# A change to a kernel

A Trainium2 kernel in Tile. Each change is traced through the code before it is run; then its result is given, and at the end why.

## The inputs

From the reference program:

~~~python
kernel_name = 'mk_gnn_resnorm_d1_gnn_r8_82d4e1'
~~~

The reference program's inputs, by name, type and shape:

~~~text
x: float32 [12500, 128]
src: int32 [200000]
dst: int32 [200000]
edge_attr_42: float32 [200000, 42]
edge_weight: float32 [200000]
node_vec: float32 [12500]
L0_gnn_w_rel1: float32 [10, 128, 128]
L0_gnn_root1: float32 [128, 128]
L0_gnn_b1: float32 [128]
L0_gnn_w_rel2: float32 [10, 128, 128]
L0_gnn_root2: float32 [128, 128]
L0_gnn_b2: float32 [128]
~~~

## The kernel

This version passes the check below. Parts that the changes do not touch are left out, as marked.

~~~python
from contextlib import ExitStack
import concourse.bass as bass
import concourse.tile as tile
from concourse import bass_isa, mybir
from concourse.bass import ds
from concourse.masks import make_identity
from concourse._compat import with_exitstack
F32 = mybir.dt.float32
BF16 = mybir.dt.bfloat16
I32 = mybir.dt.int32
AF = mybir.ActivationFunctionType
ALU = mybir.AluOpType
AX = mybir.AxisListType
PSUM = bass.MemoryType.PSUM
# ... lines 15 to 17 left out
P = 128
NREL = 10
EMB = 16
RS = 32
WN = 12
KW = NREL * WN
WZ = 48
WMAX = 120
SPREAD = 128
G = 16
QB = 4
# ... lines 29 to 39 left out
YB = 512
RN = 2 * YB
RW = RN + WMAX
RT = 11
# ... lines 44 to 49 left out
READY = 6
LOW = 1 << 13
TOPN = (1 << 14) - 1
OFF = 80
W = 128
# ... lines 55 to 57 left out
@with_exitstack
def rgcn_resnorm_kernel(ctx: ExitStack, tc: tile.TileContext, x, src, dst, attr, w_rel1, root1, b1,
                        w_rel2, root2, b2, out):
    nc = tc.nc
    N, C = x.shape
    E = src.shape[0]
    D = attr.shape[1]
    CE = CT * P
    NT = -(-E // P)
    NCH = -(-NT // CT)
    parts = [(t, min(QB, NT - t)) for t in range(0, NT, QB)]
    NPT = len(parts)
# ... lines 70 to 78 stand in the diff
        if k == NBLK - 1:
            return NT
        f = starts[k + 1] / N
        t = int((E * f + 5 * (E * f * (1 - f)) ** 0.5) / P) + 2
        if t >= NT:
            return NT
        return min(a + n for a, n in parts if a + n >= t)
    HALF = NT * P - E
    STEP = P * N // E
    assert STEP * E == P * N and C == P and E % GT == 0 and 0 < HALF < P and NT % CT and parts[-1][1] > 1
    assert all(s % P == 0 for s in starts)
    assert all(done_after(k) * STEP + OFF < starts[k] + RN for k in range(NBLK) if done_after(k) < NT)
    assert all(N <= starts[k] + RN for k in range(NBLK) if done_after(k) == NT)
    def finished_in(k):
        return -(-done_after(k) // QB) - 1 + BEHIND
    K0, K1 = KSEEN
    NR = (NT - QB * (finished_in(K0) + READY)) // RT
    T0 = NT - RT * NR
    ER = RT * P
    assert NR <= P and T0 <= 2 * CT and ER < 2048 and 2048 * LOW <= 1 << 24
    epochs = []
    for k in range(K0, K1 + 1):
        r = max(0, -(-(QB * (finished_in(k) + READY) - T0) // RT))
        assert r < NR and (not epochs or epochs[-1][1] < r)
        epochs.append((k, r))
    rows_of = [(k, r, (epochs + [(0, NR)])[i + 1][1]) for i, (k, r) in enumerate(epochs)]
    first_seen = {k: T0 + RT * r for k, r in epochs}
    def table_of(t):
        e = max(i for i, (_, r) in enumerate(epochs) if T0 + RT * r <= t)
        return e % 2
    groups, mean, var = [], [], []
    for k, a, b in rows_of:
        f = starts[k + 1] / N
        groups.append((a, b, min(ER, int(ER * (1 - f) + 4.25 * (ER * f * (1 - f)) ** 0.5) + 1), ER * (1 - f),
                       SIGMAS ** 2 * ER * f * (1 - f)))
        mean += [ER * (1 - f)] * (b - a)
        var += [ER * f * (1 - f)] * (b - a)
    cap_of = [cap for a, b, cap, *_ in groups for _ in range(a, b)]
    def extents(a, b, base):
        to, at = [], base
        for r in range(a, b):
            m, d = sum(mean[a:r]), (SIGMAS ** 2 * sum(var[a:r])) ** 0.5
            e, g = sum(mean[a:r + 1]), (SIGMAS ** 2 * sum(var[a:r + 1])) ** 0.5
            to.append((max(base, int(base + m - d) - 1), int(base + e + g) + 3))
        return to
    def row_width(r):
        f = 1 - starts[max(k for k, a in epochs if a <= r) + 1] / N
# ... lines 126 to 132 left out
    sections, slots, extent = [], 0, [{}, {}]
    for l, (a, last) in enumerate(((0, SPLIT), (SPLIT, NR))):
# ... lines 135 to 146 left out
        slots = -(-slots // P) * P
# ... lines 148 to 160 left out
    const = ctx.enter_context(tc.tile_pool(name="const", bufs=1))
    dram = ctx.enter_context(tc.tile_pool(name="dram", bufs=1, space=DRAM))
    fin = ctx.enter_context(tc.tile_pool(name="fin", bufs=1))
    small = ctx.enter_context(tc.tile_pool(name="small", bufs=2))
    ps_f = ctx.enter_context(tc.tile_pool(name="ps_f", bufs=2, space=PSUM))
# ... lines 166 to 173 left out
    keep = fast.enter_context(tc.tile_pool(name="keep", bufs=1))
    rows_ = fast.enter_context(tc.tile_pool(name="rows", bufs=2))
    gpool = fast.enter_context(tc.tile_pool(name="gpool", bufs=GB))
    dpool = fast.enter_context(tc.tile_pool(name="dpool", bufs=OB))
# ... lines 178 to 180 left out
    prep = first_layer.enter_context(tc.tile_pool(name="prep", bufs=1))
# ... lines 182 to 187 left out
    cc = keep.tile([P, 2, NREL, RW], F32, name="cc")
    def chunk_rows(c):
        return min(CT, NT - c * CT)
    def rows_from(to, a, c, left, n):
        p = chunk_rows(c)
        last = c == NCH - 1
# ... lines 194 to 209 left out
    def turned(t, c, shift=0):
# ... lines 211 to 213 left out
        pt = ps_f.tile([P, YB], F32, name="pf")
        nc.tensor.transpose(pt[:, :p], t[:p], ident[:p, :p])
        return pt, t0, p
    def to_edges(to, at, c):
        pt, t0, p = at
# ... lines 219 to 233 left out
    columns = const.tile([P, W], F32, name="columns")
    nc.gpsimd.iota(columns, pattern=[[1, W]], base=0, channel_multiplier=0,
                   allow_small_or_imprecise_dtypes=True)
# ... lines 237 to 245 left out
    place = const.tile([P, 1], F32, name="place")
    nc.gpsimd.iota(place, pattern=[[0, 1]], base=0, channel_multiplier=1, allow_small_or_imprecise_dtypes=True)
    low = const.tile([P, 1], F32, name="low")
    nc.gpsimd.iota(low, pattern=[[0, 1]], base=16 * (STEP * T0 - OFF), channel_multiplier=16 * STEP * RT,
                   allow_small_or_imprecise_dtypes=True)
# ... lines 251 to 253 left out
    at = [0]
# ... lines 255 to 261 left out
    identb = const.tile([P, P], BF16, name="identb")
# ... lines 263 to 276 left out
    flag_i = const.tile([1, 1], I32, name="flag_i")
    b_i = keep.tile([NCH, CT], I32, name="b_i")
# ... lines 279 to 283 left out
    def places():
        off = keep.tile([NCH, CT], F32, name="off")
        early(0, nc.vector.tensor_tensor(off, b_i, even, op=ALU.subtract))
        b_f = keep.tile([NCH, CT], F32, name="b_f")
        lows = keep.tile([NCH, CT], F32, name="lows")
        early(0, nc.vector.memset(lows, 0.0))
        for size in (YB, P):
            for k in range(NBLK - 1):
                if done_after(k) < NT and starts[k + 1] - starts[k] == size:
                    early(0, nc.vector.scalar_tensor_tensor(lows, even, STEP * done_after(k) - 0.5, lows,
                                                            op0=ALU.is_gt, op1=ALU.add))
            if size == YB:
                early(0, nc.vector.tensor_scalar(lows, lows, float(YB // P), None, op0=ALU.mult))
        early(0, nc.vector.tensor_scalar(lows, lows, float(P), None, op0=ALU.mult))
        early(0, nc.vector.tensor_scalar(b_f, off, float(OFF), -float(OFF), op0=ALU.min, op1=ALU.max))
        early(0, nc.vector.tensor_tensor(b_f, b_f, even, op=ALU.add))
        early(0, nc.vector.tensor_tensor(b_f, b_f, lows, op=ALU.max))
        early(0, nc.vector.tensor_tensor(lows, b_i, lows, op=ALU.is_lt))
        early(0, nc.vector.tensor_scalar(b_i, b_f, 0.0, float(N - 1), op0=ALU.max, op1=ALU.min))
        early(0, nc.vector.tensor_scalar(b_i, b_i, RN - 1, None, op0=ALU.bitwise_and))
        nc.vector.tensor_tensor(off, off, off, op=ALU.mult)
        nc.vector.tensor_scalar(off, off, float(OFF) ** 2 + 0.5, None, op0=ALU.is_gt)
        nc.vector.tensor_tensor(off, off, lows, op=ALU.max)
        worst = keep.tile([NCH, 1], F32, name="worst")
        nc.vector.tensor_reduce(worst, off, axis=AX.X, op=ALU.max)
        nc.vector.tensor_tensor(fl[:NCH], fl[:NCH], worst, op=ALU.max)
    seen_below = keep.tile([P, 1], F32, name="seen_below")
    rooms = keep.tile([P, 3], F32, name="rooms")
    some = keep.tile([P, 1], F32, name="some")
    def more(to, r, by):
        nc.vector.tensor_scalar(some, place, r - 0.5, float(by), op0=ALU.is_gt, op1=ALU.mult)
        nc.vector.tensor_tensor(to, to, some, op=ALU.add)
    def row_limits():
        nc.vector.memset(seen_below, float(starts[K0 + 1]))
        for i in range(3):
            nc.vector.memset(rooms[:, i:i + 1], float(groups[0][2 + i]))
        was_k, was = starts[K0 + 1], groups[0]
        for (k, r, _), now in zip(rows_of[1:], groups[1:]):
            more(seen_below, r, starts[k + 1] - was_k)
            for i in range(3):
                more(rooms[:, i:i + 1], r, now[2 + i] - was[2 + i])
# ... lines 325 to 330 stand in the diff
            nc.vector.tensor_scalar(u[:, c:c + 1], place, float(c * P), None, op0=ALU.add)
        low_of = [-(-extent[r >= SPLIT][r][1] // P) for r in range(NR - 1)]
        low_of[SPLIT - 1] = UX
        high_of = [extent[r >= SPLIT][r][0] // P for r in range(1, NR)]
        for to, first in zip(reach_of, (low_of, high_of)):
            nc.vector.memset(to, 0.0)
            for i, t in enumerate(first):
# ... lines 338 to 343 stand in the diff
        nc.vector.tensor_scalar(b, b, float(N - 1), -1.0, op0=ALU.min, op1=ALU.mult)
        nc.vector.tensor_scalar(b, b, float(TOPN), None, op0=ALU.add)
        yield 1
    wsb, rsb, bsb = [], [], []
    def weights_in():
        for l, (wr, ro, bi) in enumerate(((w_rel1, root1, b1), (w_rel2, root2, b2))):
            t = const.tile([P, NREL, C], F32, name=f"w{l}")
            later(nc.sync.dma_start(t, wr.rearrange("r d o -> d r o")))
            wsb.append(t)
            t = const.tile([P, C], F32, name=f"root{l}")
            later(nc.sync.dma_start(t, ro))
# ... lines 355 to 358 left out
    def argmax(c, ty, v, p, n, pool, ri, top):
        early(c, nc.vector.tensor_reduce(top[:p], v, axis=AX.X, op=ALU.max))
        eq = pool.tile([P, n, NREL], F32, name="eq")
        nc.vector.tensor_tensor(eq[:p], v, top[:p, :, None].to_broadcast([p, n, NREL]), op=ALU.is_equal)
        nc.vector.tensor_tensor(eq[:p], eq[:p], ri[:p, None, :].to_broadcast([p, n, NREL]), op=ALU.mult)
        nc.vector.tensor_reduce(top[:p], eq[:p], axis=AX.X, op=ALU.max)
        nc.vector.tensor_scalar(ty, top[:p], -1.0, float(NREL), op0=ALU.mult, op1=ALU.add)
# ... lines 366 to 375 left out
    def types_in(c):
        p = chunk_rows(c)
        last = c == NCH - 1
        d_i = prep.tile([P, P + L + 1], I32, name="d_i")
        if last:
# ... lines 381 to 393 left out
    def types_out(c, got):
        p = chunk_rows(c)
        last = c == NCH - 1
        n = p - 1 if last else p
        d_i, ty, _ = got
# ... lines 399 to 413 left out
    def checked(c, d_f):
        p = chunk_rows(c)
        bad = prep.tile([P, P], F32, name="bad")
        far = prep.tile([P, P], F32, name="far")
# ... lines 418 to 452 left out
            pc = ps_f.tile([P, 4, P], F32, name="pf")
# ... lines 454 to 475 left out
    def prepared(c):
# ... lines 477 to 493 left out
        at = keys_turned(c, got, d_f)
# ... lines 495 to 500 left out
        yield 1
        for d in range(1, L + 1, DB):
            eq = same(c, kh, d)
            yield 1
            pc = summed_up(c, eq, d, pc)
            yield 1
        yield LAND - 1
        held = [pc]
        del pc
        at = weights_turned(c, held)
        yield LAND
        weights_out(c, at)
    def block(k):
        n0, n = ranges[-1][k]
        return n0, n, [(t, min(P, n - t * P)) for t in range(-(-n // P))]
    def rows_dma(sb, dr, k, store):
        n0, n, _ = block(k)
        full = n // P
        pairs = []
        if full:
            pairs.append((sb[:, :full], dr[n0:n0 + full * P, :].rearrange("(t p) c -> p t c", p=P)))
        if n % P:
            pairs.append((sb[:n % P, full], dr[n0 + full * P:n0 + n, :]))
        for a, b in pairs:
            nc.sync.dma_start(b, a) if store else nc.sync.dma_start(a, b)
    zero = const.tile([P, YB], F32, name="zero")
    def rows_in(k):
        last = "e" if k == len(ranges[-1]) - 1 else ""
        xb = fin.tile([P, len(block(k)[2]) if last else 4, C], F32, name="xb" + last)
        rows_dma(xb, x, k, False)
        return xb
    def features_in(k, l, xb):
        n0, n, subs = block(k)
        last = "e" if k == len(ranges[-1]) - 1 else ""
        fT = fin.tile([P, (len(subs) if last else 4) * P], F32, name="fT" + last)
        if l:
            nc.sync.dma_start(fT[:, :n], hT[:, n0:n0 + n])
            return fT
        pt = ps_f.tile([P, YB], F32, name="pf")
        for t, h in subs:
            nc.tensor.transpose(pt[:, t * P:t * P + h], xb[:h, t, :], ident[:h, :h])
        nc.scalar.activation(fT[:, :n], pt[:, :n], AF.Copy)
        return fT
    def summed(fT, k, l):
        n0, n, subs = block(k)
        po = ps_f.tile([P, YB], F32, name="pf")
        nc.tensor.matmul(po[:, :n], rsb[l], fT[:, :n], start=True, stop=False)
        nc.tensor.matmul(po[:, :n], ident, acc[:, n0:n0 + n], start=False, stop=True)
        return shifted(po, k, l)
    def shifted(po, k, l):
        n = block(k)[1]
        a = fin.tile([P, YB], F32, name="a")
        nc.scalar.activation(a[:, :n], po[:, :n], AF.Identity if l else AF.Relu, bias=bsb[l])
        return a
    def block_rows(a, k, l):
        n0, n, subs = block(k)
        pr = ps_f.tile([P, 4, C], F32, name="pf")
        for t, h in subs:
            nc.tensor.transpose(pr[:h, t, :], a[:, t * P:t * P + h], ident)
        if not l:
            nc.sync.dma_start(hT[:, n0:n0 + n], a[:, :n])
            hb = fin.tile([P, 4, C], F32, name="hb")
            for p, s in spans(k):
                nc.scalar.activation(hb[:p, s], pr[:p, s], AF.Copy)
            rows_dma(hb, hD, k, True)
        return pr
    def spans(k):
        n = block(k)[1]
        return [(p, slice(a, b)) for p, a, b in ((P, 0, n // P), (n % P, n // P, -(-n // P))) if p and b > a]
    def normed(k, xb, pr):
        v = fin.tile([P, 4, C], F32, name="v")
        mv = small.tile([P, 4, 2], F32, name="mv")
        rstd = small.tile([P, 4], F32, name="rstd")
        _, n, subs = block(k)
# ... lines 575 to 583 left out
        o = fin.tile([P, 4, C], F32, name="o")
        for t, h in subs:
            nc.vector.tensor_scalar(o[:h, t, :], v[:h, t, :], mv[:h, t, 0:1], rstd[:h, t:t + 1],
                                    op0=ALU.subtract, op1=ALU.mult)
        rows_dma(o, out, k, True)
    HELD = "clamped to a node on the chip"
    def cleared(l, k, h):
        n0, n, _ = block(k)
        o = n0 % RN
        H = NREL // 2
        nc.scalar.activation(cc[:, l, h * H:(h + 1) * H, o:o + n], zero[:, None, :n].to_broadcast([P, H, n]), AF.Copy)
    def folded(ls, k, w):
        if block(k)[0] % RN or not k:
            return
        s, e = cc[:, ls, :, :w], cc[:, ls, :, RN:RN + w]
        nc.vector.tensor_tensor(s, s, e, op=ALU.add)
        nc.vector.memset(e, 0.0)
    def projected(k, l, last, po=None, more=True, ring=None):
        n0, n, _ = block(k)
        o = n0 % RN
        if po is None:
            po = ps_f.tile([P, YB], F32, name="pf")
# ... lines 606 to 611 stand in the diff
    def stored(hb, b, k):
        rows_dma(hb, XH[b][:, C:], k, True)
    def gathered(g, j, table, idx, n):
        nc.gpsimd.indirect_dma_start(out=g[:, j * C:(j + n) * C], out_offset=None, in_=table,
                                     in_offset=bass.IndirectOffsetOnAxis(ap=idx, axis=0))
    def weighted(oh, j, m, w):
        s = oh[:, j * m:(j + 1) * m]
        nc.scalar.activation(s, s, AF.Copy, scale=w)
    def ones(keys, cols, n, w):
        oh = dpool.tile([P, YB], F32, name="oh")
        m = NREL * w
        o = oh[:, :n * m]
        if w == WN:
            nc.vector.tensor_tensor(o.rearrange("p (t m) -> p t m", m=m), cols[:, None, :m].to_broadcast([P, n, m]),
                                    keys[:, :, None].to_broadcast([P, n, m]), op=ALU.is_equal)
        else:
            nc.vector.tensor_tensor(o.rearrange("p (t r n) -> p t r n", r=NREL, n=w),
                                    cols[:, None, :, :w].to_broadcast([P, n, NREL, w]),
                                    keys[:, :, None, None].to_broadcast([P, n, NREL, w]), op=ALU.is_equal)
        return oh
    def offsets(row, t0, n, limits):
        lims = [limits(t0 + j) for j in range(n)]
        lims = [(lo % RN, hi % RN) if lo // RN == hi // RN else (0, RN - 1) for lo, hi in lims]
        vals = nc.values_load_multi_w_load_instructions(
            row, engines=[DVE], min_val=min(a for a, _ in lims), max_val=max(b for _, b in lims),
            skip_runtime_bounds_check_because="clamped to these nodes on the chip")[1]
        return [nc.s_assert_within(v, a, b, skip_runtime_bounds_check_because="clamped to these nodes on the chip")
                for v, (a, b) in zip(vals, lims)]
    def sum_into(ls, zp, at, off, w, shift=0):
        m = NREL * w
        if ls.stop - ls.start == 2:
            s = cc[:, :, :, ds(off, w)]
            z = zp[:, at:at + 2 * m].rearrange("c (l r n) -> c l r n", r=NREL, n=w)
        else:
            s = cc[:, ls.start, :, shift:][:, :, ds(off, w)]
            z = zp[:, at:at + m].rearrange("c (r n) -> c r n", n=w)
        nc.vector.tensor_tensor(s, s, z, op=ALU.add)
    class Later:
        def __init__(self):
            self.due = []
        def at(self, t, f):
            self.due.append((t, f))
        def run(self, t):
            while True:
                now = [d for d in self.due if d[0] <= t]
                if not now:
                    return
                for d in now:
                    self.due.remove(d)
                    d[1](t)
        def job(self, t, g, unit):
            def step(t):
                wait = next(g, None)
                if wait is not None:
                    self.at(t + wait * unit, step)
            self.at(t, step)
    ALL, ONE, TWO = slice(0, 2), slice(0, 1), slice(1, 2)
    END = 1 << 30
    def table_rows(b, a):
        n = min(2 * YB, N - a)
        h = n // P * P
        nc.scalar.dma_start(XH[b][a:a + n, :C], x[a:a + n, :])
        if h:
            nc.scalar.dma_start(XH[b][a:a + h, C:].rearrange("(t p) c -> p t c", p=P),
                                zero[:, None, :C].to_broadcast([P, h // P, C]))
        if n - h:
            nc.scalar.dma_start(XH[b][a + h:a + n, C:], zero[:n - h, :C])
    def layer_1():
        todo = Later()
        done = 0
        zps, ohs, xbs, fTs = {}, {}, {}, {}
# ... lines 683 to 689 stand in the diff
            u = QB if t < NT else 0
            folded(ALL, k, WN)
            po = [projected(k, 0, (rsb[0], fTs[k]))]
            both = starts[k + 1] > bounds(T0)[0] if k + 1 < NBLK else True
            reused = starts[k] + RN < N
            assert not reused or t + 7 * u <= (starts[k] + RN - OFF - WN) // STEP
            def rows_out(_):
                a = po.pop()
                a = fin_a.setdefault(k, shifted(a, k, 0))
                pr = ps_f.tile([P, 4, C], F32, name="pf")
                n0, n, subs = block(k)
                for i, h in subs:
                    nc.tensor.transpose(pr[:h, i, :], a[:, i * P:i * P + h], ident)
                po.append(pr)
            def rows_kept(_):
                pr = po.pop()
                hb = fin.tile([P, 4, C], F32, name="hb")
                for p, s in spans(k):
                    nc.scalar.activation(hb[:p, s], pr[:p, s], AF.Copy)
                rows_dma(hb, hD, k, True)
                if k <= K1:
                    first = 0 if k <= K0 else (k - K0) % 2
                    stored(hb, first, k)
                    if k < K1:
                        assert k <= K0 or t >= first_seen[k - 1]
                        when = t + 8 * QB if k < K0 else first_seen[k] + 2 * QB
                        todo_late.append((when, lambda t: stored(hb, 1 - first, k)))
            def second(_):
                po.append(projected(k, 1, (rsb[1], fin_a.pop(k)), more=both))
            def second_kept(_):
                n0, n, _ = block(k)
                p2 = po.pop()
                t2 = fin.tile([P, YB], F32, name="v")
# ... lines 723 to 734 stand in the diff
            if k + 1 < NBLK - 1:
                def fetch(t):
                    xbs[k + 1] = rows_in(k + 1)
                def turn(t):
                    n0, n, subs = block(k + 1)
                    pt = ps_f.tile([P, YB], F32, name="pf")
                    for i, h in subs:
                        nc.tensor.transpose(pt[:, i * P:i * P + h], xbs[k + 1][:h, i, :], ident[:h, :h])
                    po.append(pt)
                def turned_kept(t):
                    n0, n, subs = block(k + 1)
                    pt = po.pop()
                    fTs[k + 1] = fin.tile([P, 4 * P], F32, name="fT")
                    nc.scalar.activation(fTs[k + 1][:, :n], pt[:, :n], AF.Copy)
                todo.at(t + u, fetch)
                todo.at(t + 5 * u, turn)
                todo.at(t + 6 * u, turned_kept)
        fin_a = {}
        todo_late = []
        xbs[0] = rows_in(0)
        fTs[0] = features_in(0, 0, xbs[0])
        jobs = Later()
        for c in range(1, NCH):
            jobs.job(max(0, (c - 1) * CP - 3) * QB, prepared(c), QB)
# ... lines 759 to 765 stand in the diff
                nc.scalar.activation(cc[:, 1].rearrange("p r n -> p (r n)")[:, a:a + m], zero[:, :m], AF.Copy)
            jobs.at((2 + i) * QB, wipe)
        for p in range(-AHEAD, NPT + BEHIND):
            if p + AHEAD < NPT:
                t0, n = parts[p + AHEAD]
                ohs[p + AHEAD] = ones(keyE[:, t0:t0 + n], iotaP, n, WN)
            if 0 <= p + AHEAD - 1 < NPT:
                t0, n = parts[p + AHEAD - 1]
                for j in reversed(range(n)):
                    weighted(ohs[p + AHEAD - 1], j, KW, wE[:, t0 + j:t0 + j + 1])
            if p < 0:
                continue
            t = p * QB
            if p < NPT:
# ... lines 780 to 784 left out
                slot = [p % 2 * QB + j if plain else 2 * j for j in range(n)]
# ... lines 786 to 792 left out
                zps[p] = [ps_z.tile([P, YB], F32, name="zp") for _ in range(0, n, 2)]
                for j in range(n):
                    i = t0 + j
                    zp, a = zps[p][j // 2], j % 2 * 2 * KW
                    for l in (0, 1) if i >= T0 else (0,):
                        nc.tensor.matmul(zp[:, a + l * KW:a + (l + 1) * KW], g[:, (slot[j] + l) * C:(slot[j] + l + 1) * C],
                                         oh[:, j * KW:(j + 1) * KW], start=True, stop=True)
            if p == NPT - CP // 4:
                xbs[NBLK - 1] = rows_in(NBLK - 1)
                fTs[NBLK - 1] = features_in(NBLK - 1, 0, xbs[NBLK - 1])
            jobs.run(t)
            q = p - BEHIND
            if q >= 0:
                t0, n = parts[q]
                if t0 % CT == 0:
                    row = rows_.tile([1, CT], I32, name="row")
# ... lines 809 to 812 left out
                for j in range(n):
                    i = t0 + j
                    sum_into(ALL if i >= T0 else ONE, zps[q][j // 2], j % 2 * 2 * KW, offs[i % G], WN)
                del zps[q]
                while done < NBLK and t0 + n >= done_after(done):
                    finish(done, t)
                    done += 1
            todo.run(t)
# ... lines 821 to 823 left out
        todo.run(END)
        assert not todo_late and not jobs.due
    if NCH > 1:
        sources(1)
    nc.vector.memset(zero, 0.0)
    nc.sync.dma_start(CN[:, E:], zero[:1, :HALF])
    flat = cc[:, 0].rearrange("p r n -> p (r n)")
    for a in range(0, NREL * RW, YB):
        m = min(NREL * RW - a, YB)
        nc.scalar.activation(flat[:, a:a + m], zero[:, :m], AF.Copy)
# ... lines 834 to 846 left out
    weights_in()
    with tc.manual_schedule():
        layer_1()
    first_layer.close()
    comp = fast.enter_context(tc.tile_pool(name="comp", bufs=1))
    ps_m = fast.enter_context(tc.tile_pool(name="ps_m", bufs=1, space=PSUM))
    ps_y = fast.enter_context(tc.tile_pool(name="ps_y", bufs=3, space=PSUM))
    idxB = comp.tile([P, NT2], I32, name="idxB")
    keyB = comp.tile([P, NT2], F32, name="keyB")
    wB = comp.tile([P, NT2], F32, name="wB")
    rowB = comp.tile([1, NT2], I32, name="rowB")
# ... lines 858 to 878 stand in the diff
            whole = NR - 1 if to is Si else NR
            for r, n in ((0, NR // 16 * 16), (NR // 16 * 16, whole - NR // 16 * 16)):
                nc.sync.dma_start(to[r:r + n], bass.AP(a.tensor, a.offset + o + (T0 + r * RT) * P, [[ER, n], [1, ER]]))
            if whole < NR:
# ... lines 883 to 921 stand in the diff
        nc.vector.tensor_tensor(f[:NR, 1:2], f[:NR, 1:2], f[:NR, 2:3], op=ALU.is_gt)
        nc.vector.tensor_tensor(fl[:NR], fl[:NR], f[:NR, 1:2], op=ALU.max)
        nc.vector.tensor_tensor(f[:NR, 2:3], f[:NR, 0:1], rooms[:NR, 0:1], op=ALU.is_gt)
        nc.vector.tensor_tensor(fl[:NR], fl[:NR], f[:NR, 2:3], op=ALU.max)
        start = comp.tile([P, 4], I32, name="start")
        nc.vector.tensor_tensor(start[:NR, 0:1], po[:NR, 0:1], first_of[:NR], op=ALU.add)
        nc.vector.tensor_scalar(start[:NR, 1:2], start[:NR, 0:1], P - 1, None, op0=ALU.bitwise_and)
# ... lines 929 to 962 stand in the diff
        both = bass.AP(A.tensor, A.offset, [A.ap[0], [far, 2], [1, EW]])
        def put(i, c):
            u0, u1 = c * P, min(NT2, c * P + P) - 1
# ... lines 966 to 972 stand in the diff
                                    qc[:NR, :m, None].to_broadcast([NR, m, P]), op=ALU.is_equal)
            pp = ps_f.tile([P, YB], F32, name="pf")
            for j in range(m):
                nc.tensor.matmul(pp[:p, :2 * P], hot[:, j, :p], both[:, :, j * P:(j + 1) * P], start=(j == 0), stop=(j == m - 1))
            nc.scalar.activation(packed[:p, c], pp[:p, :2 * P], AF.Copy)
        put(0, first[0])
        yield 1
        head = listed(first[0])
        for i, c in enumerate(first[1:]):
            put(i + 1, c)
            next(head, None)
            yield 1
        for _ in head:
            yield 1
        ready.add(first[0])
        for a in range(0, NREL * RW, YB):
            m = min(NREL * RW - a, YB)
            nc.scalar.activation(flat[:, a:a + m], zero[:, :m], AF.Copy)
            if a // YB % 8 == 7:
                yield 1
        ready.add("ring")
        for c in first[1:]:
            yield from listed(c)
            ready.add(c)
    def listed(c):
# ... lines 998 to 1000 left out
        li = comp.tile([P, P], I32, name="li")
        s_f = comp.tile([P, P], F32, name="bs_f")
        nc.vector.tensor_copy(li[:p], la[:p])
        si = comp.tile([P, P], I32, name="si")
        nc.vector.tensor_scalar(si[:p], li[:p], 7, None, op0=ALU.arith_shift_right)
        nc.vector.tensor_scalar(s_f[:p], si[:p], float(N - 1), None, op0=ALU.min)
        ps = ps_f.tile([P, YB], F32, name="pf")
        nc.tensor.transpose(ps[:, :p], s_f[:p], ident[:p, :p])
        ki = comp.tile([P, P], I32, name="ki")
        dn = comp.tile([P, P], F32, name="dn")
        nc.vector.tensor_copy(ki[:p], lk[:p])
        nc.vector.tensor_scalar(si[:p], ki[:p], 4, None, op0=ALU.arith_shift_right)
        b = comp.tile([P, 4], F32, name="bB")
        bi = comp.tile([P, 1], I32, name="biB")
        def by_tile(to, vals):
            nc.vector.memset(to, float(vals[0]))
            for i in range(1, p):
                if vals[i] != vals[i - 1]:
                    nc.vector.tensor_scalar(b[:, 3:4], place, i - 0.5, float(vals[i] - vals[i - 1]), op0=ALU.is_gt, op1=ALU.mult)
                    nc.vector.tensor_tensor(to, to, b[:, 3:4], op=ALU.add)
# ... lines 1021 to 1033 left out
        pk = ps_f.tile([P, YB], F32, name="pf")
# ... lines 1035 to 1049 left out
        pw = ps_f.tile([P, YB], F32, name="pf")
# ... lines 1051 to 1054 left out
    def flagged():
        pf = ps_f.tile([P, YB], F32, name="pf")
# ... lines 1057 to 1060 left out
    def layer_2():
# ... lines 1062 to 1099 left out
        for l, second, t0, n, w, c, _ in bunches:
            issued.append(issued[-1] + (0 if c else n))
        NG = issued[-1]
        def reach(b):
            _, second, t0, n, _, _, w = b
            r = [(bounds2 if second else bounds)(t) for t in range(t0, t0 + n)]
            return min(lo for lo, _ in r), max(hi for _, hi in r) + w
        reaches = [reach(b) for b in bunches]
        edge = STEP * (T0 + RT * SPLIT)
        shared = edge - OFF, edge + OFF + WN
        x_last = STEP * RT * (SPLIT - 1) + STEP * T0 - OFF
        laps = x_last // RN * RN
        ends = [list(range(0, 4 * RN, YB)) + list(range(4 * RN, laps, YB // 2)) + [laps, laps + (x_last - laps) // 2, x_last, shared[1]],
                [shared[0], shared[1]] + list(range(-(-shared[1] // RN) * RN, 11 * RN + YB, YB // 2)) + list(range(11 * RN + YB, N, YB)) + [N]]
        ranges.append([])
        walk_of, clear = [], []
        for l in range(2):
            for a, b in zip(ends[l], ends[l][1:]):
                assert 0 < b - a <= YB and a // RN == (b - 1) // RN
                ranges[-1].append((a, b - a))
                walk_of.append(l)
                clear.append(a + RN < (shared[1], N)[l] + WMAX)
# ... lines 1122 to 1124 left out
        assert ranges[-1][final][0] + ranges[-1][final][1] == shared[1]
        def done_at(k):
            n0, n = ranges[-1][k]
            return 1 + max(p for p, b in enumerate(bunches) if b[0] == walk_of[k] and (reaches[p][0] < n0 + n))
        def free_until(k):
            n0 = ranges[-1][k][0]
            p = next((p for p, b in enumerate(bunches) if b[0] == walk_of[k] and reaches[p][1] > n0 + RN), NB)
            return issued[p]
        todo, jobs = Later(), Later()
        xbs, fTs = {}, {}
        turn_of = [[k for k in range(NB2) if walk_of[k] == l] for l in range(2)]
        def fetched(k):
            if k in fTs:
                return
            n0, n, subs = block(k)
            tail = "e" if walk_of[k] or k == final else ""
            if k != partial:
                assert k != final or partial in ended
                xbs[k] = (comp if tail else fin).tile([P, 4, C], F32, name="xb" + tail)
                rows_dma(xbs[k], x, k, False)
            fTs[k] = (comp if tail else fin).tile([P, 4 * P], F32, name="fT" + tail)
            nc.sync.dma_start(fTs[k][:, :n], T2[:, n0:n0 + n])
        def finish(k, i):
            todo.run(END)
            fetched(k)
# ... lines 1150 to 1157 stand in the diff
            else:
                following = following[following.index(k) + 1:][:1]
            if k == NB2 - 1:
                following = [final]
            elif following == [final]:
                following = []
            def turn(_):
                a = fin.tile([P, YB], F32, name="a")
                nc.scalar.activation(a[:, :n], po.pop()[:, :n], AF.Copy)
                if k == partial:
                    nc.sync.dma_start(T2[:, n0:n0 + n], a[:, :n])
                    fetched(following[0])
                    return
                pr = ps_f.tile([P, 4, C], F32, name="pf")
                for b, h in subs:
                    nc.tensor.transpose(pr[:h, b, :], a[:, b * P:b * P + h], ident)
                po.append(pr)
            def norm(_):
                normed(k, xbs[k], po.pop())
                if following:
                    fetched(following[0])
            by = free_until(k) if clear[k] else END
            assert i < by, (k, i, by)
            todo.at(min(i + 6 * u, by), turn)
            if clear[k]:
                todo.at(min(i + 8 * u, by), lambda i: cleared(ring, k, 0))
                todo.at(min(i + 12 * u, by), lambda i: cleared(ring, k, 1))
            if k != partial:
                todo.at(i + 10 * u, norm)
        fetched(0)
        fetched(partial)
        due = sorted((done_at(k), k) for k in range(NB2))
        ended = set()
# ... lines 1191 to 1197 stand in the diff
        jobs.job(0, brought_together(ready, wanted), QB)
        made = 0
        for p in range(-AH, NB + BE):
            if p + AH < NB:
                l, second, t0, n, w, c, _ = bunches[p + AH]
                keys = keyB if second else keyE
                assert not second or {t0 // P, (t0 + n - 1) // P} <= ready
                ohs[p + AH] = ones(keys[:, t0:t0 + n], tables[(c, WZ) if second else WN], n, w)
            if 0 <= p + AH - 1 < NB:
                l, second, t0, n, w, c, _ = bunches[p + AH - 1]
                for j in reversed(range(n)):
                    weighted(ohs[p + AH - 1], j, NREL * w, (wB if second else wE)[:, t0 + j:t0 + j + 1])
            if p == -AH:
                jobs.run(0)
            if p < 0:
                continue
            if p < NB:
                l, second, t0, n, w, c, whole = bunches[p]
                oh = ohs.pop(p)
                zp = zps[p] = ps_y.tile([P, YB], F32, name="zp")
                if not c:
                    for j in range(n):
                        if made % GQ == 0:
                            g = gpool.tile([P, GQ * C], F32, name="g")
                        gs[second, t0 + j] = g, made % GQ
                        made += 1
                        idx = (idxB if second else idxE)[:, t0 + j:t0 + j + 1]
                        gathered(g, gs[second, t0 + j][1], hD, idx, 1)
                m = NREL * w
                for j in range(n):
                    gt, b = gs[second, t0 + j]
                    nc.tensor.matmul(zp[:, j * m:(j + 1) * m], gt[:, b * C:(b + 1) * C], oh[:, j * m:(j + 1) * m],
                                     start=True, stop=True)
                    if c + w == whole:
                        del gs[second, t0 + j], gt
                i = issued[p + 1]
            if flag is None and i >= NG - 8 * QB:
                flagged()
                flag = 0
            jobs.run(i)
            q = p - BE
            if q >= 0:
                l, second, t0, n, w, c, whole = bunches[q]
                assert not l or "ring" in ready
                for j in range(n):
                    t = t0 + j
                    if (second, t) not in offs:
# ... lines 1245 to 1256 left out
                    ring = 1 - l
# ... lines 1258 to 1275 left out
    gps = ctx.enter_context(tc.tile_pool(name="gps", bufs=1, space=PSUM))
# ... lines 1277 to 1328 left out
        oh = gp.tile([P, W], BF16, name="gohb")
        nc.vector.tensor_scalar(oh, iota, d, None, op0=ALU.is_equal)
# ... lines 1331 to 1333 left out
    def g_before(table):
        def before(e, ty):
            rel = relations(ty, F32)
            pt = gps.tile([P, P], F32, name="gpt")
# ... lines 1338 to 1360 left out
    def g_messages(l):
        def messages(st):
            _, v, g, ty = st
# ... lines 1364 to 1366 left out
            for r in range(NREL):
# ... lines 1368 to 1371 left out
                pt = gps.tile([P, P], F32, name="gpt")
# ... lines 1373 to 1381 left out
        oh = gp.tile([P, W], F32, name="gohf")
        nc.vector.tensor_scalar(oh, iota, d, None, op0=ALU.is_equal)
        pc = gps.tile([P, W], F32, name="gpc")
        nc.tensor.matmul(pc, ms, oh, start=True, stop=True)
# ... lines 1386 to 1419 left out
~~~

## The check

Each version is built for the chip and then run in the instruction-level simulator with its race detector on. The run must end, and the outputs must be finite and agree with the reference within bounds. A version can fail by a data race, a semaphore race, a deadlock, NaN or inf, wrong values, a read of memory that it has not written, or a refusal by the build. The simulator fills memory that was never written with NaN and refuses most reads of bytes that still belong to an earlier tile. Tile gives a tile its slot at its first write; tiles of one tag take their slots in the order in which the code first writes them, while other ready work may be reordered; a deadlock over slots is found when the kernel is built.

## Change 1, to the kernel above

~~~diff
--- before.py
+++ after.py
@@ -70,9 +70,9 @@
     CP = CT // QB
     NPAD = N + W
     starts = list(range(0, N - YB - 2 * P, YB))
-    starts += list(range(starts[-1] + YB, N - P, P))
+    starts += list(range(starts[-1] + YB, N, P))
     lap = N // RN * RN
-    assert starts[-1] == lap
+    assert lap in starts
     NBLK = len(starts)
     ranges = [[(a, b - a) for a, b in zip(starts, starts[1:] + [N])]]
     def done_after(k):
@@ -325,6 +325,8 @@
             was_k, was = starts[k + 1], now
     NC2 = -(-NT2 // P)
     reach_of = [keep.tile([P, NC2], F32, name=f"reach{i}") for i in range(2)]
+    first_of = keep.tile([P, 1], F32, name="first_of")
+    high = keep.tile([P, 1], F32, name="high")
     def tile_limits():
         u = keep.tile([P, NC2], F32, name="u")
         for c in range(NC2):
@@ -338,6 +340,12 @@
                 nc.vector.scalar_tensor_tensor(to, u, t - 0.5, to, op0=ALU.is_gt, op1=ALU.add)
                 if i % 8 == 7:
                     yield 1
+        nc.vector.memset(first_of, 0.0)
+        was = 0
+        for r, to in sections[1:]:
+            more(first_of, r, to - was)
+            was = to
+        nc.vector.tensor_scalar(high, low, -1.0, float(16 * TOPN + 15), op0=ALU.mult, op1=ALU.add)
         a, b = reach_of
         nc.vector.tensor_scalar(a, a, -float(STEP * RT), float(TOPN - (STEP * T0 - OFF)), op0=ALU.mult, op1=ALU.add)
         nc.vector.tensor_scalar(b, b, float(STEP * RT), float(STEP * (T0 + RT) + OFF + WN), op0=ALU.mult, op1=ALU.add)
@@ -606,6 +614,8 @@
         for r in range(NREL if more else 0):
             nc.tensor.matmul(po[:, :n], wsb[l][:, r, :], cc[:, l if ring is None else ring, r, o:o + n],
                              start=(r == 0), stop=False)
+            if ring is not None and o == 0 and k:
+                nc.tensor.matmul(po[:, :WMAX], wsb[l][:, r, :], cc[:, ring, r, RN:], start=False, stop=False)
         w, f = last
         nc.tensor.matmul(po[:, :n], w, f[:, :n], start=not more, stop=True)
         return po
@@ -683,7 +693,8 @@
         offs, row = None, None
         big = [k for k in range(NBLK) if block(k)[1] == YB]
         def finish(k, t):
-            todo.run(END)
+            if k < NBLK - 1:
+                todo.run(END)
             if k not in fTs:
                 xbs[k] = rows_in(k)
                 fTs[k] = features_in(k, 0, xbs[k])
@@ -723,12 +734,18 @@
                 nc.scalar.activation(t2[:, :n], p2[:, :n], AF.Identity, bias=bsb[1])
                 nc.sync.dma_start(T2[:, n0:n0 + n], t2[:, :n])
             todo.at(t + u, rows_out)
-            todo.at(t + 2 * u, rows_kept)
+            todo.at(t + (1 if k == NBLK - 2 else 2) * u, rows_kept)
             if reused:
                 todo.at(t + 2 * u, lambda t: cleared(0, k, 0))
                 todo.at(t + 3 * u, lambda t: cleared(0, k, 1))
-            todo.at(t + (2 if k == NBLK - 2 else 3) * u, second)
-            todo.at(t + 5 * u, second_kept)
+            if k < NBLK - 1:
+                todo.at(t + (9 if k == NBLK - 2 else 3) * u, second)
+                todo.at(t + (9 if k == NBLK - 2 else 5) * u, second_kept)
+            else:
+                todo.run(t)
+                todo.run(END)
+                todo.at(t, second)
+                todo.at(t, second_kept)
             if both:
                 todo.at(t + 6 * u, lambda t: cleared(1, k, 0))
                 todo.at(t + 7 * u, lambda t: cleared(1, k, 1))
@@ -759,7 +776,8 @@
         jobs.job(8 * QB, tile_limits(), 2 * QB)
         for b in range(2):
             for i, a in enumerate(range(0, N, 2 * YB)):
-                jobs.at((1 + (i + b * 13) * 2) * QB, lambda t, b=b, a=a: table_rows(b, a))
+                n = i + b * 13
+                jobs.at((1 + n * 3 // 2 if n < 22 else 1 + n * 2) * QB, lambda t, b=b, a=a: table_rows(b, a))
         for i, a in enumerate(range(0, NREL * RW, YB)):
             def wipe(t, a=a):
                 m = min(YB, NREL * RW - a)
@@ -858,21 +876,23 @@
     spread = comp.tile([P, NREL], F32, name="spread")
     nc.vector.tensor_scalar(spread, columns[:, :NREL], float(SPREAD), None, op0=ALU.mult)
     mask = ps_m.tile([P, 3 * YB], I32, name="go")
-    iotaM = mask[:, ER:ER + KW].bitcast(F32)
+    iotaM = mask[:, P + ER - KW:P + ER].bitcast(F32)
     nc.vector.tensor_copy(iotaM, columns[:, :KW])
     tables = {WN: iotaM}
     packed = comp.tile([P, -(-NT2 // P), 2 * P], F32, name="packed")
     def brought_together(ready, first):
-        PADS = 1024
         EW = P + ER
         spans_ = {}
         at = 0
-        for name, m in (("A", EW), ("X", PADS + ER), ("Y", PADS + ER), ("K", ER), ("S", ER), ("V", ER)):
+        for name, m in (("A", EW), ("X", EW), ("Y", EW), ("K", ER), ("S", ER), ("V", ER), ("Z", P)):
             spans_[name] = flat[:NR, at:at + m]
             at += m
-        assert 3 * ER >= 2 * EW and PADS + ER >= EW
-        A, X, Y, K, S, V = (spans_[n] for n in "AXYKSV")
+        A, X, Y, K, S, V, Z = (spans_[n] for n in "AXYKSVZ")
         Si = S.bitcast(I32)
+        skip = flat[:NR, at:at + ER // 2].bitcast(BF16)
+        turn = flat[:, at + ER // 2:at + ER].bitcast(BF16)
+        below = flat[:, EW + P:EW + P + ER // 2].bitcast(BF16)
+        at += ER
         real = E - (NT - RT) * P
         nc.vector.memset(Si[:, real:], -1)
         for to, a, o in ((Si, src, 0), (A[:, P:], CN, 0), (K, KD, L)):
@@ -883,39 +903,48 @@
                 nc.sync.dma_start(to[whole:NR, :real], bass.AP(a.tensor, a.offset + o + (NT - RT) * P, [[ER, 1], [1, real]]))
         tri, wide = flat[:, at:at + P], flat[:, at + P:at + P + NREL * WZ].rearrange("p (r n) -> p r n", n=WZ)
         assert at + P + NREL * WZ <= NREL * RW
+        yield 1
         nc.vector.tensor_tensor(wide, spread[:, :, None].to_broadcast([P, NREL, WZ]),
                                 columns[:, None, :WZ].to_broadcast([P, NREL, WZ]), op=ALU.add)
+        nc.vector.memset(below, 1.0)
+        nc.vector.tensor_scalar(below[:, :P], columns, place, None, op0=ALU.is_ge)
         nc.vector.tensor_scalar(tri, columns, place, None, op0=ALU.is_gt)
-        for c in range(0, WMAX, WZ):
-            w = min(WZ, WMAX - c)
-            t = mask[:, c * NREL:(c + w) * NREL].bitcast(F32).rearrange("p (r n) -> p r n", n=w)
-            nc.vector.tensor_scalar(t, wide[:, :, :w], float(c), None, op0=ALU.add)
-            tables[c, WZ] = t
-        assert WMAX * NREL <= ER
-        first_of = comp.tile([P, 1], F32, name="first_of")
-        nc.vector.memset(first_of, 0.0)
-        was = 0
-        for r, to in sections[1:]:
+        for r, _ in sections[1:]:
             nc.vector.memset(tri[:r, r:], 0.0)
-            more(first_of, r, to - was)
-            was = to
-        high = comp.tile([P, 1], F32, name="high")
-        nc.vector.tensor_scalar(high, low, -1.0, float(16 * TOPN + 15), op0=ALU.mult, op1=ALU.add)
-        yield 2
+        yield 1
         nc.scalar.activation(A[:, :P], zero[:NR, :P], AF.Copy)
-        for t in (X, Y):
-            for a in range(0, PADS, YB):
-                nc.scalar.activation(t[:, a:a + YB], zero[:NR], AF.Copy)
-        nc.vector.tensor_scalar(V, Si, seen_below[:NR], None, op0=ALU.is_ge)
+        nc.scalar.activation(X[:, :P], zero[:NR, :P], AF.Copy)
+        nc.scalar.activation(Y[:, :P], zero[:NR, :P], AF.Copy)
+        none = iotaM[:NR, 0:1].to_broadcast([NR, ER])
+        nc.vector.scalar_tensor_tensor(skip, Si, seen_below[:NR], none, op0=ALU.is_lt, op1=ALU.add)
+        for a in range(0, RT, 4):
+            pt = ps_f.tile([P, YB], F32, name="pf")
+            n = min(RT - a, 4)
+            for j in range(n):
+                nc.tensor.matmul(pt[:, j * P:j * P + NR], skip[:, (a + j) * P:(a + j + 1) * P], identb[:NR, :NR],
+                                 start=True, stop=True)
+            for j in range(n):
+                nc.scalar.activation(turn[:, (a + j) * P:(a + j) * P + NR], pt[:, j * P:j * P + NR], AF.Copy)
+        nc.vector.scalar_tensor_tensor(V, Si, seen_below[:NR], none, op0=ALU.is_ge, op1=ALU.add)
+        yield 1
+        before = mask[:NR, :ER].bitcast(F32)
+        for j in range(RT):
+            for a in range(0, ER, YB):
+                lo, hi = max(a, j * P), min(a + YB, ER)
+                if lo < hi:
+                    nc.tensor.matmul(before[:, lo:hi], turn[:, j * P:j * P + NR], below[:, lo - j * P:hi - j * P],
+                                     start=(j == 0), stop=((j + 1) * P >= hi))
+            if j in (1, 4):
+                yield 1
+        nc.vector.scalar_tensor_tensor(A[:, P:], Si, 128.0, A[:, P:], op0=ALU.mult, op1=ALU.add)
+        nc.vector.scalar_tensor_tensor(K, K, low[:NR], none, op0=ALU.subtract, op1=ALU.max)
         f = comp.tile([P, 4], F32, name="fB")
-        nc.vector.tensor_reduce(f[:NR, 0:1], V, axis=AX.X, op=ALU.add)
+        nc.vector.tensor_scalar(f[:NR, 0:1], before[:, ER - 1:], -1.0, float(ER), op0=ALU.mult, op1=ALU.add)
         nc.vector.tensor_tensor(f[:NR, 1:2], f[:NR, 0:1], rooms[:NR, 1:2], op=ALU.subtract)
         nc.vector.tensor_copy(f[:NR, 2:3], rooms[:NR, 2:3])
         po = ps_f.tile([P, YB], F32, name="pf")
         nc.tensor.matmul(po[:NR, :3], tri[:NR, :NR], f[:NR, :3], start=True, stop=True)
-        nc.vector.scalar_tensor_tensor(A[:, P:], Si, 128.0, A[:, P:], op0=ALU.mult, op1=ALU.add)
-        nc.vector.tensor_scalar(X[:, PADS:], V, -1.0, 1.0, op0=ALU.mult, op1=ALU.add)
-        nc.vector.tensor_scalar(K, K, low[:NR], 0.0, op0=ALU.subtract, op1=ALU.max)
+        nc.vector.scalar_tensor_tensor(before, before, float(LOW), K, op0=ALU.mult, op1=ALU.add)
         yield 1
         nc.vector.tensor_tensor(f[:NR, 1:3], f[:NR, 1:3], po[:NR, 1:3], op=ALU.add)
         nc.vector.tensor_tensor(f[:NR, 1:2], f[:NR, 1:2], f[:NR, 1:2], op=ALU.mult)
@@ -929,34 +958,45 @@
         nc.vector.tensor_scalar(start[:NR, 2:3], start[:NR, 0:1], 7, None, op0=ALU.arith_shift_right)
         nc.vector.tensor_scalar(f[:NR, 2:3], start[:NR, 1:2], -float(LOW), float(P * LOW), op0=ALU.mult, op1=ALU.add)
         nc.vector.tensor_copy(f[:NR, 3:4], start[:NR, 2:3])
-        nc.vector.tensor_scalar(K, K, f[:NR, 2:3], None, op0=ALU.add)
-        a, b = X, Y
+        d0, d1 = X.bitcast(I32), Y.bitcast(I32)
+        nc.vector.scalar_tensor_tensor(d0[:, P:], before, f[:NR, 2:3], V, op0=ALU.add, op1=ALU.mult)
+        yield 1
+        go, gl = mask[:NR, :EW - KW], Z.bitcast(I32)
+        assert 64 < KW < P
         for s in range(11):
             m = 1 << s
-            nc.vector.tensor_tensor(b[:, PADS:], a[:, PADS:], a[:, PADS - m:PADS + ER - m], op=ALU.add)
-            a, b = b, a
-            if s % 3 == 2:
-                yield 1
-        nc.vector.scalar_tensor_tensor(b[:, PADS:], a[:, PADS:], float(LOW), K, op0=ALU.mult, op1=ALU.add)
-        d0, d1 = a[:, PADS - P:].bitcast(I32), b[:, PADS - P:].bitcast(I32)
-        nc.vector.tensor_tensor(d0[:, P:], b[:, PADS:], V, op=ALU.mult)
-        yield 1
-        far = EW + 2 * (PADS + ER)
-        Q_, go = flat[:NR, far:far + EW], flat[:NR, far + EW:far + 2 * EW].bitcast(I32)
-        for s in range(11):
-            m = 1 << s
-            nc.vector.tensor_scalar(go, d0, LOW << s, None, op0=ALU.bitwise_and)
-            nc.vector.scalar_tensor_tensor(d1, go, 0.5, d0, op0=ALU.is_lt, op1=ALU.mult)
+            l = P - m
+            near = s < 7 and l < KW
+            nc.vector.tensor_scalar(go, d0[:, KW:], LOW << s, None, op0=ALU.bitwise_and)
+            if near:
+                nc.vector.tensor_scalar(gl[:, l:KW], d0[:, l:KW], LOW << s, None, op0=ALU.bitwise_and)
+                nc.vector.scalar_tensor_tensor(d1[:, l:KW], gl[:, l:KW], 0.5, d0[:, l:KW], op0=ALU.is_lt, op1=ALU.mult)
+            elif s >= 7:
+                nc.vector.tensor_copy(d1[:, :KW], d0[:, :KW])
+            nc.vector.scalar_tensor_tensor(d1[:, KW:], go, 0.5, d0[:, KW:], op0=ALU.is_lt, op1=ALU.mult)
             yield 1
-            nc.vector.copy_predicated(d1[:, :EW - m], go[:, m:], d0[:, m:])
-            nc.vector.copy_predicated(A[:, :EW - m], go[:, m:], A[:, m:])
+            c = max(m, KW)
+            for to, a in ((d1, d0), (A, A)):
+                if near:
+                    nc.vector.copy_predicated(to[:, l - m:KW - m], gl[:, l:KW], a[:, l:KW])
+                nc.vector.copy_predicated(to[:, c - m:EW - m], go[:, c - KW:], a[:, c:])
             d0, d1 = d1, d0
             yield 1
-        nc.vector.tensor_scalar(d1, d0, LOW - 1, None, op0=ALU.bitwise_and)
-        nc.vector.tensor_scalar(Q_, d1, -1.0, high[:NR], op0=ALU.mult, op1=ALU.add)
-        nc.vector.scalar_tensor_tensor(Q_, d0, 0.5, Q_, op0=ALU.is_gt, op1=ALU.mult)
+        far = 3 * EW
+        v = flat[:NR, far:far + EW]
+        for a, b, t in ((0, KW, gl[:, :KW]), (KW, EW, go)):
+            q = t.bitcast(F32)
+            nc.vector.tensor_scalar(t, d0[:, a:b], LOW - 1, None, op0=ALU.bitwise_and)
+            nc.vector.tensor_scalar(q, t, -1.0, high[:NR], op0=ALU.mult, op1=ALU.add)
+            nc.vector.scalar_tensor_tensor(v[:, a:b], d0[:, a:b], 0.5, q, op0=ALU.is_gt, op1=ALU.mult)
         nc.vector.scalar_tensor_tensor(A, d0, 0.5, A, op0=ALU.is_gt, op1=ALU.mult)
         yield 1
+        for c in range(0, WMAX, WZ):
+            w = min(WZ, WMAX - c)
+            t = mask[:, c * NREL:(c + w) * NREL].bitcast(F32).rearrange("p (r n) -> p r n", n=w)
+            nc.vector.tensor_scalar(t, wide[:, :, :w], float(c), None, op0=ALU.add)
+            tables[c, WZ] = t
+        assert WMAX * NREL <= ER
         n = -(-NT2 // P)
         assert sorted(first) == list(range(n))
         hots = [t[:, :EW].rearrange("r (c t) -> r c t", t=P) for t in (X, Y)]
@@ -966,7 +1006,9 @@
             p = u1 + 1 - u0
             m = max(-(-(P - 1 + cap_of[r]) // P) for r in range(rows_at(u0, extent[u0 >= UX])[0], rows_at(u1, extent[u1 >= UX])[1] + 1))
             assert m * P <= EW
-            qc = comp.tile([P, EW // P], F32, name="qc")
+            o = WMAX * NREL + i * (EW // P)
+            assert o + EW // P <= EW - KW
+            qc = mask[:, o:o + EW // P].bitcast(F32)
             nc.vector.tensor_scalar(qc[:NR, :m], columns[:NR, :m], f[:NR, 3:4], -float(u0), op0=ALU.add, op1=ALU.add)
             hot = hots[i % 2]
             nc.vector.tensor_tensor(hot[:, :m], columns[:NR, None, :].to_broadcast([NR, m, P]),
@@ -1150,8 +1192,9 @@
             ring = 1 - walk_of[k]
             n0, n, subs = block(k)
             u = (1 if n > YB * 5 // 8 else 0.7) if i < NG else 0
-            folded(slice(ring, ring + 1), k, WMAX)
             po = [projected(k, 1, (ident, fTs[k]), ring=ring)]
+            if n0 % RN == 0 and k:
+                nc.scalar.activation(cc[:, ring, :, RN:], zero[:, None, :WMAX].to_broadcast([P, NREL, WMAX]), AF.Copy)
             following = turn_of[walk_of[k]]
             if k == partial:
                 following = turn_of[1][1:2]
@@ -1191,7 +1234,7 @@
         busy = 0
         flag = None
         gs, ohs, zps, offs = {}, {}, {}, {}
-        AH, BE = 3, 2
+        AH, BE = 4, 2
         i = 0
         ready = set()
         wanted = list(dict.fromkeys(c for _, second, t0, n, *_ in bunches if second for c in (t0 // P, (t0 + n - 1) // P)))
~~~

### Trace

1. The diff, in order.
- `starts` runs to `N` in steps of P, so layer 1 gains one last block. `lap` only has to be among the starts.
- `first_of` and `high` move from `comp` to `keep` and are filled in `tile_limits`.
- `projected` gains a second matmul into `po[:, :WMAX]` for ring heads.
- `finish` in layer 1: the last block no longer drains `todo` first. `rows_kept`, `second` and `second_kept` of block NBLK-2 are retimed, and the last block runs `todo` inside itself. Tags "a", "hb", "v" of `fin` and "pf" of `ps_f` are touched.
- `table_rows` is retimed.
- `brought_together` counts prefixes by matmul into `mask`, with new views of `flat` and `mask`.
- `qc` moves into `mask`.
- Layer 2 replaces `folded` by the extra matmul plus a zeroing; AH becomes 4.

2. Sizes of the new block list. The old assertion `starts[-1] == lap` with `range(..., N - P, P)` puts N - lap between 129 and 256. The new list therefore holds lap and lap + P at the end, so the last block has N - lap - 128 rows, from 1 to 128. N is `x.shape[0]`, 12500 by the input list. N = 12500, E = 200000 satisfy `STEP * E == P * N` (STEP 8), NT = 1563 and HALF = 64: the starts end 12160, 12288, 12416 and the last block has 84 rows. All are multiples of 128, and the assertion on starts holds.

3. Do small last blocks break shapes? `xbe` becomes [P, 1, C], and `rows_dma` takes only the `n % P` branch, `sb[:84, 0]`. `features_in` transposes 84 rows into `pt[:, 0:84]`. `places` counts the new step 128 in its `size == P` loop, so the lower clamp reaches 12416. This closes.

4. `tile_limits`: `first_of` gets a memset, then `more`; `high` reads `low`, written by iota. All are written before layer 2 reads them, and `keep` is the pool of the fast path. This closes.

5. `projected` with ring. `start=(r == 0)` on the first matmul clears the written-bits of the whole bank for its quadrants, as the Trainium skill's PSUM page states. The `WMAX` matmul on columns 0 to 119 then adds where the bits are set and overwrites elsewhere. If n were below 120 the carried columns past n would be lost; the blocks at lap heads are 256 or 512 wide in the printed ranges, the final one here is 212, and only the `(x_last - laps) // 2` block rests on left-out values. The zeroing of `cc[:, ring, :, RN:]` follows the reads, and Tile orders it.

6. `brought_together` spaces: EW = 128 + 1408 = 1536. Spans take 3·1536 + 3·1408 + 128 = 8960, plus 1408 gives 10368, plus 128 + 480 gives 10976, against NREL·RW = 11440. `iotaM` sits at mask columns 1416 to 1535; `before` uses 0 to 1407 and `go` 0 to 1415, disjoint. `qc` starts at 1200 + 12i and is held by its assertion. The prefix matmuls are cut at multiples of 512, one bank each, with j = 0 covering every column. These close.

7. Layer 1 timing. done_after for block NBLK-2 (next start 12416): f = 0.99328, 198656 + 5·36.5 = 198839 edges, over 128 is 1553, plus 2 is 1555, rounded to a part end: 1556. The last block finishes at NT. Block NBLK-2 is finished with part q = 388 and the last with q = 390. So their times are t' = 1552 + 4·BEHIND and t' + 8. With BEHIND 2, t' = 1560 < 1563 and u = 4. BEHIND is left out; at 3 or more u would be 0 and the multipliers 1 and 9 would do nothing.

8. Events of block NBLK-2 with u = 4: `rows_out` and `rows_kept` at t' + 4, `second` and `second_kept` at t' + 36, `cleared(1, ...)` at t' + 24 and t' + 28. At the next trip, t = t' + 4, `rows_out` runs: `fin_a.setdefault(k, shifted(a, k, 0))` writes `a = fin.tile([P, YB], F32, name="a")`. Call it a1. Its last reader is `second`, through `fin_a.pop(k)` in the final matmul of `projected`.

9. The last block at t' + 8. `if k < NBLK - 1: todo.run(END)` is skipped, so `second` of NBLK-2 is still pending. The block issues its own projection, then `todo.at(t + u, rows_out)` with u = 0, then `todo.run(t)`. Due at t' + 8 are only the last block's `rows_out` and `rows_kept`; `second` of NBLK-2 at t' + 36 is not. `rows_out` calls `shifted` and first writes a second tile "a", a2.

10. Does tag "a" have two slots? `fin = ctx.enter_context(tc.tile_pool(name="fin", bufs=1))`, and `shifted` passes no other count. So a2 needs a1's slot, which is released only after all accessors of a1, including the `second` matmul. That matmul comes from the following `todo.run(END)`, later in the code.

11. Could the scheduler place that matmul earlier? Layer 1 runs under `with tc.manual_schedule()`. In code order the tensor queue holds the transposes `nc.tensor.transpose(pr[...], a[...], ident)` reading a2 before `second`'s matmuls. The transposes wait for ACT's write of a2, ACT waits for a1's release, and the release waits for a matmul behind those transposes. The cycle is closed. The previous code drained `todo` before each finish, so two tiles "a" never overlapped.

12. Other tags there: "pf" with two slots has the last block's `po`, then `pr`, each released by an ACT read; "hb" is released by its store. They add no cycle.

13. Weighing. The slot cycle on "a" is fixed by the code and would be met at build, before any value. It rests on u being nonzero, which the retiming by 9 itself presumes. The carried-column question of step 5 comes after it. The forecast is a deadlock over the single slot of tag "a".

Verdict before the run: it deadlocks (chance of passing: 17 in 100).

### Result

The version deadlocked.

~~~text
DeadlockException: Deadlock detected!
Tile a_19527 (needed by I-19528, InstActivation from kernel.py::561) is waiting for a slot of tag 'a' (without tag= or offset=, a tile's tag is its name) of pool 'fin' (bufs=1); all of that tag's slots are held by a_19505.
Tile oh_19714 (needed by I-19715, InstTensorTensor from kernel.py::635) is waiting for a slot of tag 'oh' (without tag= or offset=, a tile's tag is its name) of pool 'dpool' (bufs=6); all of that tag's slots are held by oh_19599, oh_19609, oh_19615, oh_19621, oh_19627, oh_19661.
If the tiles on a line above must be live at the same time, raise bufs= for their tag or give some of them another tag.
  line 1459, in kernel: with _tile.TileContext(nc) as tc:
~~~

## Trying a fix

Steps 9 to 11 found it: a_19527 is the last block's "a" from `shifted`, and a_19505 is block NBLK-2's, held for its later `second`, in `fin` with bufs=1. The "oh" line likely follows from the stalled queues. The last block's tile needs another slot.

~~~diff
--- before.py
+++ after.py
@@ -556,7 +556,7 @@
         nc.tensor.matmul(po[:, :n], ident, acc[:, n0:n0 + n], start=False, stop=True)
         return shifted(po, k, l)
-    def shifted(po, k, l):
+    def shifted(po, k, l, name="a"):
         n = block(k)[1]
-        a = fin.tile([P, YB], F32, name="a")
+        a = fin.tile([P, YB], F32, name=name)
         nc.scalar.activation(a[:, :n], po[:, :n], AF.Identity if l else AF.Relu, bias=bsb[l])
         return a
@@ -707,5 +707,5 @@
             def rows_out(_):
                 a = po.pop()
-                a = fin_a.setdefault(k, shifted(a, k, 0))
+                a = fin_a.setdefault(k, shifted(a, k, 0, "o" if k == NBLK - 1 else "a"))
                 pr = ps_f.tile([P, 4, C], F32, name="pf")
                 n0, n, subs = block(k)
~~~

Tag "o" of `fin` is idle in the printed layer 1 and already holds P by 512 floats, so the last block's tile waits for nothing and adds no space. The retimed order stays: rows out, then both `second` steps. `normed` first writes "o" in layer 2, after that tile's last reader. The remaining risk is a fault hidden behind this one, such as the carried columns of a narrow lap head or the new views of `flat` and `mask`. Chance of passing: 77 in 100.

The patched version passed the check.

The run confirms that giving the last block's activation the slot of tag "o" lets the build end and the outputs agree; the patched version was not run on a chip. The patch cures the fault for the check and keeps the retiming. It gives up only the independence of tag "o": the first `normed` write of layer 2 now also waits for the last block's `second`. The patch leaves the tag "oh" and its six slots as they were, and the build ends, so the 'oh' line of the message was a consequence of the stall on "a" and not a second shortage.

## Why change 1 failed

A tile gets its slot at its first write, and where all slots of its tag are held, only once an earlier holder has been released after all its accessors; the message itself gives the choice of more `bufs` or another tag. Before the change, `second` of block NBLK-2 was timed at `t + 2 * u`, and `todo.run(END)` at the head of each `finish` issued whatever was still pending, so the earlier block's `second` always came ahead of the next block's `shifted` and one slot was enough.

On a chip. The build stops while the instructions are being ordered, so no program exists and nothing reaches a chip.

The trace in hindsight. The forecast was right. Steps 8 to 11 decided it: the pending `second`, the single slot of "a", and the tensor queue order under `manual_schedule`. Step 9's "u = 0" for the last block agrees with `u = QB if t < NT else 0`, since its time lies past NT.

Step 7 rested on a guess for BEHIND; the deadlock agrees with u being nonzero but does not fix BEHIND. Step 5 left open a lap-head block narrower than `WMAX`; the patched version keeps that code and passes, so in the simulator it did no visible harm at the sizes checked. The message's 'oh' line was not foreseen.

To carry over. When a change postpones the last reader of a tile past the point where the next tile of the same tag is first written, count that tag's `bufs` and check, under manual scheduling, whether the reader stands behind a user of the new tile on its queue.
